# A change to a kernel

A Trainium2 kernel in Tile. Each change is traced through the code before it is run; then its result is given, and at the end why.

## The inputs

From the reference program:

~~~python
kernel_name = 'mk_conv_preact_d4_conv_nchw192_6d5073'
~~~

The reference program's inputs, by name, type and shape:

~~~text
x: float32 [2, 192, 96, 96]
L0_conv_w_reduce: float32 [180, 192]
L0_conv_b_reduce: float32 [180]
L0_conv_w_offset: float32 [360, 180]
L0_conv_b_offset: float32 [360]
L0_conv_w_dcnw: float32 [180, 180, 3, 3]
L0_conv_b_dcnw: float32 [180]
L0_conv_w_dcnh: float32 [180, 180, 3, 3]
L0_conv_b_dcnh: float32 [180]
L0_conv_w_expand: float32 [192, 180]
L0_conv_b_expand: float32 [192]
L0_conv_w_attn: float32 [2, 180]
L0_conv_b_attn: float32 [2]
L1_conv_merge_w: float32 [192, 192, 1, 1]
L1_conv_merge_b: float32 [192]
L2_conv_Wk: float32 [192, 192]
L2_conv_Wv: float32 [192, 192]
L2_conv_Wr: float32 [192, 192]
L2_conv_Wo: float32 [192, 192]
L2_conv_ln_g: float32 [192]
L2_conv_ln_b: float32 [192]
L2_conv_w_decay: float32 [192]
L2_conv_u: float32 [192]
L3_conv_W_in: float32 [768, 192]
L3_conv_conv_w: float32 [384, 1, 4]
L3_conv_conv_b: float32 [384]
L3_conv_W_x: float32 [44, 384]
L3_conv_W_dt: float32 [384, 12]
L3_conv_b_dt: float32 [384]
L3_conv_A_log: float32 [384, 16]
L3_conv_D: float32 [384]
L3_conv_W_out: float32 [192, 384]
~~~

## The kernel

This version passes the check below. Parts that the changes do not touch are left out, as marked.

~~~python
from contextlib import ExitStack
import concourse.bass as bass
from concourse import mybir
from concourse.masks import make_identity
F32 = mybir.dt.float32
I32 = mybir.dt.int32
AF = mybir.ActivationFunctionType
ALU = mybir.AluOpType
AX = mybir.AxisListType
PSUM = bass.MemoryType.PSUM
DRAM = bass.MemoryType.DRAM
B, C, H, W = 2, 192, 96, 96
HW = H * W
P = 128
CH = 96
CM, MH = 180, 90
G, CG, KK = 10, 18, 9
NS = 2 * G * KK
PITCH = 106
FRAME = 4
CW = 194
QW = 98
REACH = 2
PS = 4
WS = PS + 2 * REACH
WN = WS * WS
MIDDLE = (WS - 1) / 2
LT = P
TILES = ((8, 16), (4, 32), (32, 4))
STRIPS = 12
# ... lines 31 to 36 stand in the diff
EPS = 1e-5
DI, NST, DTR = 384, 16, 12
ND = DI // P
def rows_of(ap, n):
    return bass.AP(ap.tensor, ap.offset, [[0, n], [1, ap.size()]])
def halves(ap):
    return ap.rearrange("(k p) t -> p k t", k=2)
class Net:
    def __init__(self, tc, ctx, ins):
        self.tc, self.nc, self.ins = tc, tc.nc, ins
        nc = self.nc
        self.const = ctx.enter_context(tc.tile_pool(name="const", bufs=1))
        self.dram = ctx.enter_context(tc.tile_pool(name="dram", bufs=1, space=DRAM))
# ... lines 50 to 54 left out
    def load(self, name, shape, src=None, pool=None):
        t = (pool or self.const).tile(shape, F32, name=f"sb_{name}")
        self.nc.sync.dma_start(out=t, in_=self.ins[name] if src is None else src)
        return t
    def load_halves(self, name, n, pool=None):
        return self.load(name, [CH, 2, n], halves(self.ins[name]), pool)
    def new_stats(self, layer, b):
        return self.const.tile([CH, 2, N512, 6], F32, name=f"stats{layer}_{b}")
    def gn(self, layer, b, stats):
        nc, tc = self.nc, self.tc
        sc = self.const.tile([CH, 2], F32, name=f"gn_s{layer}_{b}")
        bi = self.const.tile([CH, 2], F32, name=f"gn_b{layer}_{b}")
        with tc.tile_pool(name=f"gn{layer}{b}", bufs=1) as sm, tc.tile_pool(
            name=f"gnp{layer}{b}", bufs=1, space=PSUM
        ) as ps:
            mv = sm.tile([CH, 2, 2], F32, name="mv")
            for k in range(2):
                nc.vector.bn_aggr(mv[:, k, :], stats[:, k].rearrange("p n s -> p (n s)"))
            pm = ps.tile([CH, 2], F32, name="pm")
            nc.tensor.matmul(pm, self.gmat, mv[:, :, 0], start=True, stop=True)
            mean = sm.tile([CH, 2], F32, name="mean")
            nc.vector.tensor_copy(mean, pm)
            d = sm.tile([CH, 2], F32, name="d")
            nc.vector.tensor_tensor(d, mv[:, :, 0], mean, ALU.subtract)
            nc.vector.tensor_tensor(d, d, d, ALU.mult)
            nc.vector.tensor_tensor(d, d, mv[:, :, 1], ALU.add)
            pv = ps.tile([CH, 2], F32, name="pv")
            nc.tensor.matmul(pv, self.gmat, d, start=True, stop=True)
            sd = sm.tile([CH, 2], F32, name="sd")
            nc.scalar.activation(sd, pv, AF.Sqrt, bias=self.eps[:CH])
            nc.vector.reciprocal(sc, sd)
            nc.vector.scalar_tensor_tensor(bi, mean, -1.0, sc, ALU.mult, ALU.mult)
        return sc, bi
    def normalize(self, out, x, params, k):
        sc, bi = params
# ... lines 90 to 116 stand in the diff
            xp_d, o_d, f_d, u_d, top = [], [], [], [], []
            for b in range(B):
                xp_d.append(self.dram.tile([PITCH, PITCH, CW], F32, name=f"xp_d{b}"))
                o_d.append(self.dram.tile([OB + HW + OA, 2 * NS], F32, name=f"o_d{b}"))
                f_d.append(self.dram.tile([2, CM, HW], F32, name=f"f_d{b}"))
                u_d.append(self.dram.tile([NT * LT, 2 * NS], F32, name=f"u_d{b}"))
                top.append(wp.tile([P, 8], F32, name=f"top{b}"))
            at_d = self.dram.tile([NT * LT, 4], F32, name="at_d")
# ... lines 125 to 138 stand in the diff
                    self.near0(0, xp_d[0], o_d[0], u_d[0], f_d[0], sums[0], far, top[0], con, aside)
                self.near0(1, xp_d[1], o_d[1], u_d[1], f_d[1], sums[1], far, top[1], con)
            for b in range(B):
                rv = nc.values_load(far[0:1, b : b + 1], min_val=0, max_val=1)
                with tc.If(rv > 0):
                    self.far0(b, xp_d[b], o_d[b], f_d[b], sums[b])
            we = ctx.enter_context(tc.tile_pool(name="we0", bufs=1))
            wex = self.load(
                "w_exp", [MH, 2, C], ins["w_exp"].rearrange("(k p) o -> p k o", k=2), we
            )
            bex = self.load("b_exp", [CH, 2], pool=we)
            wat = self.load(
                "w_attn", [MH, 2, 2], ins["w_attn"].rearrange("(k p) o -> p k o", k=2), we
            )
            bat = self.load("b_attn", [P, 2], rows_of(ins["b_attn"], P), we)
            for b in range(B):
# ... lines 155 to 157 left out
    def reduce_constants(self, wn, xp_d, o_d):
        nc, tc, ins = self.nc, self.tc, self.ins
        wall = wn.tile([CH, 2, CM + 2 * NS], F32, name="wall")
        bias = wn.tile([P, CM + 2 * NS], F32, name="bias")
        with tc.tile_pool(name="wr0", bufs=1) as wr, tc.tile_pool(
            name="wrp0", bufs=2, space=PSUM
        ) as ps:
            wred = self.load_halves("w_red", CM, wr)
            bred = self.load("b_red", [MH, 2], pool=wr)
            row = self.load("b_red_row", [P, CM], rows_of(ins["b_red_row"], P), wr)
            for k in range(2):
                nc.vector.tensor_copy(
                    wall[:, k, :CM].rearrange("p (e q c) -> p e q c", e=2, c=CG),
                    wred[:, k].rearrange("p (q e c) -> p e q c", e=2, c=CG),
                )
            nc.vector.tensor_copy(
                bias[:, :CM].rearrange("p (e q c) -> p e q c", e=2, c=CG),
                row.rearrange("p (q e c) -> p e q c", e=2, c=CG),
            )
            raw = self.load(
                "w_off", [MH, 2, 2 * NS], ins["w_off"].rearrange("(k p) o -> p k o", k=2), wr
            )
            woff = wr.tile([MH, 2, 2 * NS], F32, name="woff")
            for k in range(2):
                for a in range(2):
                    for cv in range(2):
                        nc.vector.tensor_copy(
                            woff[:, k].rearrange(
                                "p (t a q c e) -> p a c t q e", t=KK, a=2, c=2, e=2
                            )[:, a, cv],
                            raw[:, k].rearrange(
                                "p (a c q e t) -> p a c t q e", a=2, c=2, t=KK, e=2
                            )[:, a, cv],
                        )
            for k in range(2):
                back = wr.tile([MH, 2, CH], F32, name="back")
                for m in range(2):
                    pt = ps.tile([P, 2 * NS], F32, name="pt")
                    nc.tensor.transpose(
                        pt[:MH, :CH], wred[:, k, m * MH : (m + 1) * MH], self.ident[:CH, :CH]
                    )
                    nc.vector.tensor_copy(back[:, m], pt[:MH, :CH])
                pt = ps.tile([P, 2 * NS], F32, name="pt")
                for m in range(2):
                    nc.tensor.matmul(pt[:CH], back[:, m], woff[:, m], start=m == 0, stop=m == 1)
                nc.vector.tensor_copy(wall[:, k, CM:], pt[:CH])
            many = wr.tile([MH, 2, P], F32, name="many")
            nc.vector.tensor_copy(many, bred.unsqueeze(2).to_broadcast([MH, 2, P]))
            pt = ps.tile([P, 2 * NS], F32, name="pt")
            for m in range(2):
                nc.tensor.matmul(pt, many[:, m], woff[:, m], start=m == 0, stop=m == 1)
            nc.vector.tensor_copy(bias[:, CM:], pt)
# ... lines 210 to 230 left out
    def reduce0(self, x, gn, wall, bias, xp_d, o_d, sb, ps, name):
        nc = self.nc
        cut = (CM + 2 * NS) // 2
        for p0 in range(0, HW, P):
            xt = sb.tile([CH, 2, P], F32, name="xt")
            nc.sync.dma_start(out=xt, in_=halves(x)[:, :, p0 : p0 + P])
            xn = sb.tile([CH, 2, P], F32, name="xn")
            for k in range(2):
                self.normalize(xn[:, k], xt[:, k], gn, k)
            xk = sb.tile([P, CW + 2 * NS], F32, name="xk")
            nc.gpsimd.memset(xk[:, CM:CW], 0.0)
            for i in range(2):
                pr = ps.tile([P, 512], F32, name=name)
                for k in range(2):
                    nc.tensor.matmul(
                        pr[:, :cut],
                        xn[:, k],
                        wall[:, k, i * cut : (i + 1) * cut],
                        start=k == 0,
                        stop=k == 1,
                    )
                if i == 0:
                    nc.vector.tensor_tensor(xk[:, :CM], pr[:, :CM], bias[:, :CM], ALU.add)
                    nc.vector.tensor_tensor(
                        xk[:, CW : CW + cut - CM], pr[:, CM:cut], bias[:, CM:cut], ALU.add
                    )
                else:
                    nc.vector.tensor_tensor(
                        xk[:, CW + cut - CM :], pr[:, :cut], bias[:, cut:], ALU.add
                    )
            nc.scalar.dma_start(out=o_d[OB + p0 : OB + p0 + P], in_=xk[:, CW:])
            at = p0
            while at < p0 + P:
                y, x0 = at // W, at % W
                n = min(W - x0, p0 + P - at)
                nc.scalar.dma_start(
                    out=xp_d[FRAME + y, FRAME + x0 : FRAME + x0 + n], in_=xk[at - p0 : at - p0 + n, :CW]
                )
                at += n
            yield
    def near_constants(self, wn, at_d):
        nc, tc, ins = self.nc, self.tc, self.ins
        con = {}
        base = wn.tile([P, len(TILES), 2, NS], F32, name="base")
        with tc.tile_pool(name="pl0", bufs=1) as tmp:
            lane = tmp.tile([P, 1], F32, name="lane")
# ... lines 277 to 292 left out
            at = tmp.tile([P, len(TILES), 4], F32, name="at")
            inner = tmp.tile([P, 2], F32, name="inner")
            whole = tmp.tile([P, 1], F32, name="whole")
            for kind, (rows, columns) in enumerate(TILES):
                row, column = at[:, kind, 0:1], at[:, kind, 2:3]
                count(row, lane, columns, rows)
                nc.vector.scalar_tensor_tensor(
                    column, row, float(-columns), lane, ALU.mult, ALU.add
                )
                for a, (v, n) in enumerate(((row, rows), (column, columns))):
                    first = at[:, kind, 2 * a + 1 : 2 * a + 2]
# ... lines 304 to 308 left out
                for a in range(2):
                    for cv in range(2):
                        nc.vector.tensor_scalar(
                            base[:, kind, a].rearrange(
                                "p (q c t e) -> p c q t e", c=2, t=KK, e=2
                            )[:, cv],
                            raw.rearrange("p (a c q e t) -> p a c q t e", a=2, c=2, t=KK, e=2)[
# ... lines 316 to 322 left out
            nt = STRIPS * 6
            ramp(corner[:, 0, :nt], [[8, STRIPS], [0, 6]], -1)
            ramp(corner[:, 1, :nt], [[0, STRIPS], [16, 6]], -1)
            nc.vector.memset(corner[:, 0, nt : nt + 3], float(W - 1))
            ramp(corner[:, 1, nt : nt + 3], [[32, 3]], -1)
            ramp(corner[:, 0, nt + 3 :], [[32, 4]], -1)
            nc.vector.memset(corner[:, 1, nt + 3 :], float(W - 1))
            where = tmp.tile([P, NT, 4], F32, name="where")
            for kind, (t0, n) in enumerate(((0, nt), (nt, 3), (nt + 3, 4))):
                for a in range(2):
                    nc.vector.tensor_tensor(
                        where[:, t0 : t0 + n, 2 * a : 2 * a + 2],
                        at[:, kind, 2 * a : 2 * a + 2].unsqueeze(1).to_broadcast([P, n, 2]),
# ... lines 336 to 339 left out
        con["base"] = base
        step = wn.tile([P, WS], F32, name="step")
        for w in range(WS):
            nc.vector.memset(step[:, w : w + 1], float(w))
        con["step"] = step
        num = wn.tile([P, NS], F32, name="num")
        ramp(num, [[1, NS]], 1)
        con["num"] = num
        numt = wn.tile([P, NT], F32, name="numt")
        ramp(numt, [[256, NT]], 0)
        con["numt"] = numt
        ones = wn.tile([P, 1], F32, name="ones")
        nc.vector.memset(ones, 1.0)
        con["ones"] = ones
        mid = wn.tile([P, 1], F32, name="mid")
        nc.vector.memset(mid, -MIDDLE)
        con["mid"] = mid
# ... lines 357 to 376 stand in the diff
        nc.vector.memset(b2, 0.0)
# ... lines 378 to 386 stand in the diff
        nc, tc = self.nc, self.tc
        with ExitStack() as ctx:
# ... lines 389 to 395 stand in the diff
            rest = CM - P
            tot1 = s1.tile([P, 2, STRIPS + 1], F32, name="tot1")
# ... lines 398 to 406 stand in the diff
                if y0 + rows > H + PS:
                    rows = PS
                    nc.gpsimd.memset(raw, 0.0)
                for t in range(KK):
                    first = OB + (y0 + 1 - t // 3) * W + x0 + 1 - t % 3
                    nc.sync.dma_start(
                        out=raw[: rows * columns, t],
                        in_=bass.AP(
                            o_d.tensor,
                            o_d.offset + first * 2 * NS + t * (2 * NS // KK),
                            [[2 * NS * W, rows], [2 * NS, columns], [1, 2 * NS // KK]],
                        ),
                    )
                u = s4.tile([P, 2, NS], F32, name="u")
                nc.vector.tensor_tensor(
                    u.rearrange("p a (s t e) -> p t (a s) e", t=KK, e=2),
                    raw.rearrange("p t (s e) -> p t s e", e=2),
                    con["base"][:, kind].rearrange("p a (s t e) -> p t (a s) e", t=KK, e=2),
                    ALU.add,
                )
                nc.sync.dma_start(
                    out=u_d[tile * LT : (tile + 1) * LT], in_=u.rearrange("p a s -> p (a s)")
                )
                away = s1.tile([P, 2, NS], F32, name="away")
                nc.scalar.activation(away, u, AF.Abs, bias=con["mid"])
                out = s1.tile([P, NS], F32, name="out")
                nc.vector.tensor_tensor(out, away[:, 0], away[:, 1], ALU.max)
                nc.vector.scalar_tensor_tensor(
                    out, out, MIDDLE, con["num"], ALU.is_gt, ALU.mult
                )
                nc.vector.max(lst[:, tile], out)
                return u
            def hats(u, l, ng):
                n = ng * 4 * KK
                h = sb.tile([P, 2, 8 * KK, WS], F32, name="h")
                hs = h[:, :, :n]
                nc.vector.tensor_tensor(
                    hs,
                    u[:, :, 8 * KK * l : 8 * KK * l + n].unsqueeze(3).to_broadcast([P, 2, n, WS]),
                    con["step"].unsqueeze(1).unsqueeze(1).to_broadcast([P, 2, n, WS]),
                    ALU.subtract,
                )
                nc.scalar.activation(hs, hs, AF.Abs)
# ... lines 450 to 456 stand in the diff
                        nc.sync.dma_start(
                            out=xw[e * WN : (e + 1) * WN, i],
                            in_=xp_d[y : y + WS, x : x + WS, e * CM // 2 : e * CM // 2 + XW],
                        )
                return xw
            def weigh(h, g):
                n = 2 * KK
# ... lines 464 to 472 left out
                st = ss.tile([P, n, LT], F32, name="st")
                for q0 in range(0, n, 4):
                    m = min(4, n - q0)
                    pt = pst.tile([P, 4, LT], F32, name="pt")
                    for q in range(m):
                        nc.tensor.transpose(
                            pt[:, q],
                            sp[:, 2 * (q0 + q) : 2 * (q0 + q) + 2].rearrange("p e w -> p (e w)"),
                            self.ident,
# ... lines 482 to 489 stand in the diff
                n = 2 * KK if ng == 2 else KK
                i = 0
                while i < len(patches):
                    m = 1 if ng == 2 else min(3, len(patches) - i)
                    pv = psv.tile([P, 512], F32, name="pv")
                    for at, (win, r0, c0, nr, ncol, _, _) in enumerate(patches[i : i + m]):
                        w = n * nr * ncol
                        for q in range(4):
                            e = q % 2
                            pair, lane, s0 = (
                                (q // 2, q * 32, 0) if ng == 2 else (0, q // 2 * 64 + e * 32, q // 2 * KK)
                            )
                            g = 2 * l + pair
                            nc.tensor.matmul(
                                pv[lane : lane + 32, at * w : (at + 1) * w],
                                xw[e * WN : (e + 1) * WN, win, g * CG : g * CG + 32],
                                sts[pair][e * WN : (e + 1) * WN].rearrange(
                                    "p s (r c) -> p s r c", c=columns
                                )[:, s0 : s0 + n, r0 : r0 + nr, c0 : c0 + ncol],
                                start=True,
                                stop=True,
                                tile_position=(e * WN, lane),
                            )
                    for at, (_, _, _, nr, ncol, vr, vc) in enumerate(patches[i : i + m]):
                        w = n * nr * ncol
                        nc.scalar.copy(
                            val[:, :n, vr : vr + nr, vc : vc + ncol],
                            pv[:, at * w : (at + 1) * w].rearrange(
                                "p (s r c) -> p s r c", s=n, c=ncol
# ... lines 519 to 541 stand in the diff
                r0, n = lo - first, hi - lo
                for at, c in parts:
                    nc.vector.tensor_tensor(
                        fa[at, c, r0 : r0 + n, W:],
                        fa[at, c, r0 : r0 + n, W:],
                        ed[at, c, lo + 2 : hi + 2],
                        ALU.add,
                    )
                for c in range(3):
                    f = s1.tile([P, 8 * W], F32, name="f")
                    nc.scalar.activation(
# ... lines 553 to 555 left out
                        bias=con["b1"][:, c : c + 1] if c < 2 else con["b2"],
# ... lines 557 to 563 left out
                    for cv in range(2) if c == 2 else (c,):
                        at = slice(cv * 64, cv * 64 + rest) if c == 2 else slice(0, P)
# ... lines 566 to 568 left out
                            else f_d[cv, :P, lo * W : hi * W],
                            in_=f[at, : n * W],
                        )
            parts = [(slice(0, P), 0), (slice(0, P), 1)]
            parts += [(slice(cv * 64, cv * 64 + rest), 2) for cv in range(2)]
            fa = s1.tile([P, 3, 10, W + 4], F32, name="fa")
            nc.gpsimd.memset(fa, 0.0)
# ... lines 576 to 645 stand in the diff
                    else:
                        to = fa[at, c, : ny + 2, 48 * j : 48 * j + nx + 2]
# ... lines 648 to 653 stand in the diff
                nc.sync.dma_start(out=sums[c, :P].unsqueeze(1), in_=t1)
            t2 = s1.tile([P, 1], F32, name="t2")
            nc.vector.tensor_reduce(t2, tot2, AX.X, ALU.add)
            for cv in range(2):
                nc.sync.dma_start(
                    out=sums[cv, P:].unsqueeze(1), in_=t2[cv * 64 : cv * 64 + rest]
                )
            more = s1.tile([P, 2], F32, name="more")
            nc.vector.tensor_reduce(
                more[:, 0:1], lst[:, :, 7:8].rearrange("p n o -> p (n o)"), AX.X, ALU.max
            )
            some = sb.tile([P, 4 * KK, WN], F32, name="sp").rearrange("p s w -> p (s w)")
            some = some[:, : NT * 8].rearrange("p (n s) -> p n s", s=8)
            nc.vector.tensor_scalar(some, lst, 0.0, None, ALU.is_gt)
            nc.vector.tensor_tensor(
                lst, lst, con["numt"].unsqueeze(2).to_broadcast([P, NT, 8]), ALU.add
# ... lines 670 to 672 left out
            nc.vector.tensor_copy(more[:, 1:2], top[:, FEW : FEW + 1])
            for _ in steps:
                pass
            m1 = s1.tile([P, 1], F32, name="m1")
            nc.vector.tensor_reduce(m1, more, AX.X, ALU.max)
            pm = pst.tile([P, 512], F32, name="pt")
            nc.tensor.transpose(pm[0:1, :P], m1, self.ident)
            m2 = s1.tile([1, 1], F32, name="m2")
# ... lines 681 to 683 left out
            pm = pst.tile([P, 512], F32, name="pt")
            nc.tensor.matmul(pm[:, 0:1], con["one"], m2, start=True, stop=True)
            none = s1.tile([P, 1], F32, name="none")
            nc.vector.tensor_scalar(none, pm[:, 0:1], -1.0, 1.0, ALU.mult, ALU.add)
            nc.vector.tensor_scalar(top, top, none, None, ALU.mult)
    def far0(self, b, xp_d, o_d, f_d, sums_d):
        nc, tc, ins = self.nc, self.tc, self.ins
        S = G * KK
        with ExitStack() as ctx:
            wp = ctx.enter_context(tc.tile_pool(name=f"w0f{b}", bufs=1))
            sb = ctx.enter_context(tc.tile_pool(name=f"d0{b}", bufs=1))
            pst = ctx.enter_context(tc.tile_pool(name=f"d0t{b}", bufs=2, space=PSUM))
            psf = ctx.enter_context(tc.tile_pool(name=f"d0f{b}", bufs=2, space=PSUM))
            quad_d = self.dram.tile([QW * QW * G, 4 * CG], F32, name=f"quad_d{b}")
# ... lines 698 to 701 left out
            wd = wp.tile([P, 2, KCH, CM], F32, name="wd")
            full = (KCH - 1) * P
            for cv in range(2):
                src = ins["w_dcn"][cv]
                nc.sync.dma_start(
                    out=wd[:, cv, : KCH - 1, :],
                    in_=src[:full].rearrange("(i p) o -> p i o", p=P),
                )
                nc.sync.dma_start(
                    out=wd[: G * KK * CG - full, cv, KCH - 1, :], in_=src[full:]
                )
            bd = self.load("b_dcn", [MH, 2, 2], pool=wp)
            sums = wp.tile([MH, 2, 2], F32, name="sums")
            nc.vector.memset(sums, 0.0)
            corner = FRAME - 1
            with tc.For_i(0, QW, 1) as y:
                q = sb.tile([QW, 4, 2, G // 2, CG], F32, name="q")
                for i in range(2):
                    nc.sync.dma_start(
                        out=q[:, 2 * i : 2 * i + 2].rearrange("x j e q c -> x j (e q c)"),
                        in_=bass.AP(
                            xp_d.tensor,
                            xp_d.offset + ((i + corner) * PITCH + corner) * CW + y * (PITCH * CW),
# ... lines 725 to 734 left out
            with tc.For_i(0, HW // P, 1) as ti:
# ... lines 736 to 768 left out
                wt = sb.tile([P, 2, 2, NS], F32, name="wt")
# ... lines 770 to 782 left out
                for cv in range(2):
# ... lines 784 to 800 left out
                    val = sb.tile([P, S, CG], F32, name="val")
# ... lines 802 to 804 left out
                    size = [min(P, S * CG - i * P) for i in range(KCH)]
                    for i0 in range(0, KCH, 4):
                        pt = pst.tile([P, 4, P], F32, name="pt")
# ... lines 808 to 843 left out
    def missed0(self, b, few, sm, sb):
# ... lines 845 to 847 left out
        def new(shape=(), dt=F32):
# ... lines 849 to 889 left out
        lane = sm.tile([P, 1], F32, name="lane")
# ... lines 891 to 899 left out
        pair, rest = split(s, 4 * KK)
        cv, rest = split(rest, 2 * KK)
        tap, odd = split(rest, 2)
        ky, kx = split(tap, 3)
# ... lines 904 to 921 left out
        spot, weight, inside, at = None, [], [], []
# ... lines 923 to 937 left out
        got = sm.tile([P, FEW, 4, CW], F32, name="got")
# ... lines 939 to 998 left out
    def expand0(self, b, x, out, f_d, sums, few, wex, bex, wat, bat, new):
        nc, tc = self.nc, self.tc
        T = 512
        with tc.tile_pool(name=f"e0{b}", bufs=3) as sb, tc.tile_pool(
            name=f"e0s{b}", bufs=1
        ) as sm, tc.tile_pool(name=f"e0p{b}", bufs=4, space=PSUM) as ps, tc.tile_pool(
            name=f"e0q{b}", bufs=1, space=PSUM
        ) as pa:
# ... lines 1007 to 1044 left out
            at = sm.tile([P, 2], F32, name="at")
# ... lines 1046 to 1072 left out
            for n in range(HW // T):
                cols = slice(n * T, (n + 1) * T)
# ... lines 1075 to 1080 left out
                xt = sb.tile([CH, 2, T], F32, name="xt")
# ... lines 1082 to 1117 left out
    def layer1(self, x, out, stats):
        nc, tc = self.nc, self.tc
        R = 16
        T = R * W
        new = [self.new_stats(2, b) for b in range(B)]
        gns = [self.gn(1, b, stats[b]) for b in range(B)]
        with tc.tile_pool(name="w1", bufs=1) as wp, tc.tile_pool(
            name="l1", bufs=2
        ) as sb, tc.tile_pool(name="l1p", bufs=4, space=PSUM) as ps:
            wm = self.load_halves("w_merge", C, wp)
            bm = self.load("b_merge", [CH, 2], pool=wp)
            for b in range(B):
                for r in range(0, H, R):
                    lo, hi = max(r - 1, 0), min(r + R + 1, H)
                    i0, n = lo - (r - 1), hi - lo
                    xt = sb.tile([CH, 2, R + 2, W], F32, name="xt")
# ... lines 1134 to 1165 left out
                    for i in range(T // 512):
                        cols = slice(i * 512, (i + 1) * 512)
# ... lines 1168 to 1192 left out
    def layer2(self, x, out, stats):
        nc, tc, ins = self.nc, self.tc, self.ins
        T = 512
        NC = HW // T
        HP = P // 2
        new = [self.new_stats(3, b) for b in range(B)]
        gns = [self.gn(2, b, stats[b]) for b in range(B)]
        with ExitStack() as ctx:
            wp = ctx.enter_context(tc.tile_pool(name="w2", bufs=1))
            sb = ctx.enter_context(tc.tile_pool(name="l2", bufs=2))
            ss = ctx.enter_context(tc.tile_pool(name="l2s", bufs=3))
# ... lines 1204 to 1208 left out
            def packed(name):
                t = wp.tile([P, 2], F32, name=f"p_{name}")
                src = ins[name]
# ... lines 1212 to 1240 left out
            def centered(put, h):
                for g in range(3):
                    pt = pm.tile([P, T], F32, name="pm")
                    n = h(g)[0].shape[-1]
                    for to, b in parts(g):
                        src = [(slice(0, P), b), (slice(b * HP, (b + 1) * HP), 2)]
                        for i, (at, k) in enumerate(src):
                            same = k == g
                            nc.tensor.matmul(
# ... lines 1250 to 1254 left out
                                tile_position=(at.start, to.start),
# ... lines 1256 to 1262 left out
            for m in range(2):
                pt = pm.tile([P, T], F32, name="pm")
                cols = slice(m * CH, (m + 1) * CH)
# ... lines 1266 to 1278 left out
            def project(wt, g, xn, pool, name):
                pe = pool.tile([P, T], F32, name=name)
                for to, b in parts(g):
                    cols = slice(0, P) if g < 2 else slice(P, C)
                    for k in range(2):
                        nc.tensor.matmul(
# ... lines 1285 to 1289 left out
                            tile_position=(0, to.start),
                        )
                return pe
            def wkv(g, xn, back, last):
# ... lines 1294 to 1323 left out
                b2 = weight(ss, "b2", -1.0, w)
# ... lines 1325 to 1345 left out
            def load(c):
                xts, xns = [], []
                for b in range(B):
                    xt = sb.tile([CH, 2, T], F32, name=f"xt{b}")
# ... lines 1350 to 1356 left out
            last = [None] * 3
# ... lines 1358 to 1363 left out
            last = [None] * 3
            for c in reversed(range(NC)):
                xt, xn = load(c)
# ... lines 1367 to 1396 left out
                for b in range(B):
                    yo = sb.tile([CH, 2, T], F32, name="yo")
                    at = slice(b * HP, (b + 1) * HP)
                    for m in range(2):
                        cols = slice(m * CH, (m + 1) * CH)
                        pt = pm.tile([P, T], F32, name="pm")
                        nc.tensor.matmul(pt[:CH], wo[:, 0, cols], h[:, b], start=True, stop=False)
                        nc.tensor.matmul(
# ... lines 1405 to 1409 left out
                            tile_position=(at.start, 0),
# ... lines 1411 to 1419 left out
    def layer3(self, x, out, stats):
        nc, tc, ins = self.nc, self.tc, self.ins
        T = 512
        NC = HW // T
        NBC = 2 * NST
        gns = [self.gn(3, b, stats[b]) for b in range(B)]
        with ExitStack() as ctx:
            wp = ctx.enter_context(tc.tile_pool(name="w3", bufs=1))
            sb = ctx.enter_context(tc.tile_pool(name="l3", bufs=2))
            s1 = ctx.enter_context(tc.tile_pool(name="l3s", bufs=1))
            sc = ctx.enter_context(tc.tile_pool(name="l3c", bufs=4))
            dr = ctx.enter_context(tc.tile_pool(name="l3d", bufs=2, space=DRAM))
            ps = ctx.enter_context(tc.tile_pool(name="l3p", bufs=1, space=PSUM))
# ... lines 1433 to 1439 left out
            src = ins["w_x"].rearrange("(d p) o -> p d o", p=P)
# ... lines 1441 to 1450 left out
            b2 = self.load("b_dt", [P, ND], pool=wp)
# ... lines 1452 to 1459 left out
            def prepare(b, c):
                xt = sb.tile([CH, 2, T], F32, name="xt")
# ... lines 1462 to 1465 left out
                us = sb.tile([P, ND, T], F32, name="us")
# ... lines 1467 to 1520 left out
            def scan(c, n, got, acc):
                _, us, _, xd, br, dl, du = got
# ... lines 1523 to 1540 left out
            def finish(b, c, got, acc):
                xt, us, zs = got[:3]
                y = s1.tile([P, ND, T], F32, name="y")
                for d in range(ND):
                    nc.vector.scalar_tensor_tensor(
                        y[:, d], us[:, d], dsk[:, d : d + 1], acc[d], ALU.mult, ALU.add
                    )
                    nc.gpsimd.tensor_tensor(y[:, d], y[:, d], zs[:, d], ALU.mult)
                for m in range(2):
                    pe = ps.tile([P, T], F32, name="pe")
                    for d in range(ND):
                        nc.tensor.matmul(
                            pe[:CH],
                            w_out[:, d, m * CH : (m + 1) * CH],
                            y[:, d],
                            start=d == 0,
                            stop=d == ND - 1,
                        )
                    nc.vector.tensor_tensor(xt[:, m], pe[:CH], xt[:, m], ALU.add)
                nc.sync.dma_start(out=halves(out[b])[:, :, c * T : (c + 1) * T], in_=xt)
            steps = [(b, c) for b in range(B) for c in range(NC)]
            got = prepare(*steps[0])
            for s, (b, c) in enumerate(steps):
# ... lines 1564 to 1570 left out
                got = then
def network(tc, ins, out):
    with ExitStack() as ctx:
# ... lines 1574 to 1576 left out
        stats = net.layer0(x, xs[0])
        stats = net.layer1(xs[0], xs[1], stats)
        stats = net.layer2(xs[1], xs[2], stats)
        net.layer3(xs[2], out, stats)
def arrays_of(inputs):
# ... lines 1582 to 1589 left out
    got = {
# ... lines 1591 to 1648 left out
~~~

## The check

Each version is built for the chip and then run in the instruction-level simulator with its race detector on. The run must end, and the outputs must be finite and agree with the reference within bounds. A version can fail by a data race, a semaphore race, a deadlock, NaN or inf, wrong values, a read of memory that it has not written, or a refusal by the build. The simulator fills memory that was never written with NaN and refuses most reads of bytes that still belong to an earlier tile. Tile gives a tile its slot at its first write; tiles of one tag take their slots in the order in which the code first writes them, while other ready work may be reordered; a deadlock over slots is found when the kernel is built.

## Change 1, to the kernel above

~~~diff
--- before.py
+++ after.py
@@ -31,6 +31,7 @@
 NT = STRIPS * 6 + 3 + 4
 XW = 104
 OB, OA = 194, 388
+MAIN = 7
 FEW = 4
 N512 = HW // 512
 KCH = -(-G * KK * CG // P)
@@ -90,27 +91,21 @@
         self.nc.vector.tensor_scalar(
             out, x, sc[:, k : k + 1], bi[:, k : k + 1], ALU.mult, ALU.add
         )
-    def stats_of(self, src, layer):
+    def stats_of(self, src, layer, b):
         nc, tc = self.nc, self.tc
-        out = []
-        with tc.tile_pool(name=f"st{layer}", bufs=3) as sb:
-            for b in range(B):
-                stats = self.new_stats(layer, b)
-                for n in range(0, N512, 3):
-                    xt = sb.tile([CH, 2, 3 * 512], F32, name="xt")
-                    nc.sync.dma_start(
-                        out=xt, in_=halves(src[b])[:, :, n * 512 : (n + 3) * 512]
-                    )
-                    for i in range(3):
-                        for k in range(2):
-                            nc.vector.bn_stats(
-                                stats[:, k, n + i, :], xt[:, k, i * 512 : (i + 1) * 512]
-                            )
-                out.append(stats)
-        return out
+        stats = self.new_stats(layer, b)
+        with tc.tile_pool(name=f"st{layer}{b}", bufs=4) as sb:
+            for n in range(0, N512, 3):
+                xt = sb.tile([CH, 2, 3 * 512], F32, name="xt")
+                nc.sync.dma_start(out=xt, in_=halves(src[b])[:, :, n * 512 : (n + 3) * 512])
+                for i in range(3):
+                    for k in range(2):
+                        nc.vector.bn_stats(
+                            stats[:, k, n + i, :], xt[:, k, i * 512 : (i + 1) * 512]
+                        )
+        return stats
     def layer0(self, x, out):
         nc, tc, ins = self.nc, self.tc, self.ins
-        stats = self.stats_of(x, 0)
         new = [self.new_stats(1, b) for b in range(B)]
         with ExitStack() as ctx:
             wp = ctx.enter_context(tc.tile_pool(name="w0", bufs=1))
@@ -125,14 +120,14 @@
             far = wp.tile([1, B], I32, name="far")
             sums = [self.dram.tile([2, CM], F32, name=f"sums_d{b}") for b in range(B)]
             with tc.tile_pool(name="wn0", bufs=1) as wn:
+                gns = [self.gn(0, 0, self.stats_of(x, 0, 0))]
                 wall, bias = self.reduce_constants(wn, xp_d, o_d)
-                gns = [self.gn(0, 0, stats[0])]
                 with tc.tile_pool(name="r0", bufs=4) as sb, tc.tile_pool(
                     name="r0p", bufs=3, space=PSUM
                 ) as ps:
                     for _ in self.reduce0(x[0], gns[0], wall, bias, xp_d[0], o_d[0], sb, ps, "pr"):
                         pass
-                gns.append(self.gn(0, 1, stats[1]))
+                gns.append(self.gn(0, 1, self.stats_of(x, 0, 1)))
                 con = self.near_constants(wn, at_d)
                 with tc.tile_pool(name="r1", bufs=2) as sb:
                     aside = (x[1], gns[1], wall, bias, xp_d[1], o_d[1], sb)
@@ -357,20 +352,16 @@
         one = wn.tile([1, P], F32, name="one")
         nc.vector.memset(one, 1.0)
         con["one"] = one
-        wd = wn.tile([P, 2, KK, 2, CM], F32, name="wd")
+        wd = wn.tile([MAIN * CG, 2, KK, CM], F32, name="wd")
         wl = wn.tile([P, KK, CM], F32, name="wl")
-        nc.gpsimd.memset(wd, 0.0)
         nc.gpsimd.memset(wl, 0.0)
         for cv in range(2):
             src = ins["w_dcn"][cv].rearrange("(g t c) o -> g c t o", g=G, t=KK)
             for g in range(G):
-                at = g % 4 * 32
-                if g < 8:
-                    dst = wd[at : at + CG, cv, :, g // 4, :]
-                else:
-                    at += cv * 64
-                    dst = wl[at : at + CG]
-                nc.sync.dma_start(out=dst, in_=src[g])
+                at = g * CG if g < MAIN else cv * 64 + (g - MAIN) * CG
+                nc.gpsimd.dma_start(
+                    out=wd[at : at + CG, cv] if g < MAIN else wl[at : at + CG], in_=src[g]
+                )
         con["wd"], con["wl"] = wd, wl
         b1 = wn.tile([P, 2], F32, name="b1")
         b2 = wn.tile([P, 1], F32, name="b2")
@@ -378,9 +369,9 @@
         rest = CM - P
         for cv in range(2):
             src = ins["b_dcn"][:, cv]
-            nc.sync.dma_start(out=b1[:MH, cv : cv + 1], in_=src[:, 0:1])
-            nc.sync.dma_start(out=b1[MH:, cv : cv + 1], in_=src[: P - MH, 1:2])
-            nc.sync.dma_start(out=b2[cv * 64 : cv * 64 + rest], in_=src[P - MH :, 1:2])
+            nc.gpsimd.dma_start(out=b1[:MH, cv : cv + 1], in_=src[:, 0:1])
+            nc.gpsimd.dma_start(out=b1[MH:, cv : cv + 1], in_=src[: P - MH, 1:2])
+            nc.gpsimd.dma_start(out=b2[cv * 64 : cv * 64 + rest], in_=src[P - MH :, 1:2])
         con["b1"], con["b2"] = b1, b2
         return con
     def near0(self, b, xp_d, o_d, u_d, f_d, sums, far, top, con, aside=None):
@@ -389,7 +380,7 @@
             sb = ctx.enter_context(tc.tile_pool(name=f"n0{b}", bufs=2))
             s1 = ctx.enter_context(tc.tile_pool(name=f"n0s{b}", bufs=1))
             ss = ctx.enter_context(tc.tile_pool(name=f"n0t{b}", bufs=3))
-            s4 = ctx.enter_context(tc.tile_pool(name=f"n0u{b}", bufs=7))
+            s4 = ctx.enter_context(tc.tile_pool(name=f"n0u{b}", bufs=3))
             pst = ctx.enter_context(tc.tile_pool(name=f"n0q{b}", bufs=3, space=PSUM))
             psv = ctx.enter_context(tc.tile_pool(name=f"n0w{b}", bufs=2, space=PSUM))
             psf = ctx.enter_context(tc.tile_pool(name=f"n0f{b}", bufs=1, space=PSUM))
@@ -398,9 +389,6 @@
             tot2 = s1.tile([P, STRIPS + 1], F32, name="tot2")
             lst = s1.tile([P, NT, 8], F32, name="lst")
             origin = FRAME - REACH
-            def shifted(ap, t, c0, ny, nx):
-                ky, kx = t // 3, t % 3
-                return ap[..., 2 - ky : 2 - ky + ny, c0 + 2 - kx : c0 + 2 - kx + nx]
             def positions(kind, tile, y0, x0):
                 rows, columns = TILES[kind]
                 raw = sb.tile([P, KK, 2 * NS // KK], F32, name="raw")
@@ -450,7 +438,7 @@
                 nc.scalar.activation(hs, hs, AF.Relu, bias=con["ones"], scale=-1.0)
                 return h
             def windows(corners):
-                xw = sb.tile([P, 25, XW], F32, name="xw")
+                xw = sb.tile([P, 8, XW], F32, name="xw")
                 for i, (y, x) in enumerate(corners):
                     y, x = y + origin, x + origin
                     for e in range(2):
@@ -482,8 +470,12 @@
                         )
                     nc.scalar.copy(st[:, q0 : q0 + m], pt[:, :m])
                 return st
-            def sample(val, u, xw, l, kind, patches):
+            def sample(u, xw, l, kind, size, patches):
                 ng = 2 if l < 2 else 1
+                val = sb.tile([P, 2 * KK * LT], F32, name="val")
+                val = val[:, : 2 * KK * size[0] * size[1]].rearrange(
+                    "p (s r c) -> p s r c", r=size[0], c=size[1]
+                )
                 h = hats(u, l, ng)
                 sts = [weigh(h, g) for g in range(ng)]
                 columns = TILES[kind][1]
@@ -519,23 +511,55 @@
                             ),
                         )
                     i += m
-            def convolve(pfs, l, val, ny, nx):
-                for m in range(2):
-                    cols = slice(0, P) if m == 0 else slice(P, CM)
-                    for t in range(KK):
-                        for cv in range(2):
-                            to = pfs[cv] if m == 0 else pfs[2][cv * 64 : cv * 64 + rest]
-                            at = slice(cv * 64, cv * 64 + 64) if l == 2 else slice(0, P)
-                            wt = con["wl"][at, t] if l == 2 else con["wd"][:, cv, t, l]
-                            nc.tensor.matmul(
-                                shifted(to, t, 0, ny, nx),
-                                wt[:, cols],
-                                val[at, t if l == 2 else cv * KK + t, :ny, :nx],
-                                start=l == 0 and t == 0,
-                                stop=l == 2 and t == KK - 1,
-                                skip_group_check=True,
-                                tile_position=(at.start, m * cv * 64),
-                            )
+                return val
+            def gathered(main, more, l, val, at):
+                n = val.shape[2] * val.shape[3]
+                val = val.rearrange("p s r c -> p s (r c)")
+                for q in range(4):
+                    g = 4 * l + q
+                    if g < MAIN:
+                        nc.sync.dma_start(
+                            out=main[g * CG : (g + 1) * CG, :, at : at + n],
+                            in_=val[q * 32 : q * 32 + CG],
+                        )
+                        continue
+                    for cv in range(2) if l < 2 else (q // 2,):
+                        e = g - MAIN if l < 2 else q % 2 + 1
+                        lane = cv * 64 + e * CG
+                        s0 = cv * KK if l < 2 else 0
+                        nc.sync.dma_start(
+                            out=more[lane : lane + CG, :, at : at + n],
+                            in_=val[q * 32 : q * 32 + CG, s0 : s0 + KK],
+                        )
+            def convolve(pfs, main, more, kind):
+                for l in range(2):
+                    for m in range(2):
+                        cols = slice(0, P) if m == 0 else slice(P, CM)
+                        for t in range(KK):
+                            ky, kx = 2 - t // 3, 2 - t % 3
+                            for cv in range(2):
+                                to = pfs[cv] if m == 0 else pfs[2][cv * 64 : cv * 64 + rest]
+                                if kind == 0:
+                                    to = to[:, ky : ky + 8, kx : kx + 48].rearrange(
+                                        "p y (e x) -> p e y x", x=16
+                                    )
+                                elif kind == 1:
+                                    to = to[:, ky : ky + 2, kx : kx + 96].rearrange(
+                                        "p y (e x) -> p e y x", x=32
+                                    )
+                                else:
+                                    to = to[:, ky : ky + H + 2, kx : kx + 2]
+                                at = slice(cv * 64, cv * 64 + 64) if l else slice(0, MAIN * CG)
+                                wt = con["wl"][at, t] if l else con["wd"][:, cv, t]
+                                nc.tensor.matmul(
+                                    to,
+                                    wt[:, cols],
+                                    more[at, t] if l else main[:, cv * KK + t],
+                                    start=l == 0 and t == 0,
+                                    stop=l == 1 and t == KK - 1,
+                                    skip_group_check=True,
+                                    tile_position=(at.start, m * cv * 64),
+                                )
             def done(i, fa, ed):
                 first = 8 * i - 2
                 lo, hi = max(first, 0), min(first + 8, H)
@@ -576,70 +600,41 @@
             ed = s1.tile([P, 3, H + 4, 4], F32, name="ed")
             nt = STRIPS * 6
             def plan(kind, i, j):
-                tiles, corners = [], []
-                if kind == 2:
-                    for m in range(4):
-                        patches = []
-                        for a in range(8 if m < 3 else 1):
-                            y = 32 * m + 4 * a
-                            patches.append((len(corners), 4 * a, 0, 4 if y < 96 else 2, 2, y, 0))
-                            corners.append((y - 1, W - 1))
-                        tiles.append((nt + 3 + m, patches))
-                    return tiles, corners, (H + 2, 2)
+                tiles = []
                 rows, columns = TILES[kind]
-                for e in range(3):
-                    patches = []
-                    for a in range(8):
+                for e in range(4 if kind == 2 else 3):
+                    patches, corners = [], []
+                    for a in range(8 if kind < 2 or e < 3 else 1):
                         r, c = a // (columns // 4) * 4, a % (columns // 4) * 4
-                        x = (48 * j if kind == 0 else 0) + columns * e + c
-                        y = 8 * i + r if kind == 0 else W
+                        y = (8 * i, W, 32 * e)[kind] + r
+                        x = (48 * j + 16 * e, 32 * e, W)[kind] + c
                         patches.append(
-                            (
-                                len(corners),
-                                r,
-                                c,
-                                4 if kind == 0 else 2,
-                                4,
-                                r,
-                                columns * e + c,
-                            )
+                            (a, r, c, min(4, H + 2 - y), min(4, W + 2 - x), r, c)
                         )
                         corners.append((y - 1, x - 1))
-                    tiles.append((6 * i + 3 * j + e if kind == 0 else nt + e, patches))
-                return tiles, corners, (8, 48) if kind == 0 else (2, 96)
-            def ahead(kind, i, j):
-                tiles, corners, size = plan(kind, i, j)
-                xw = windows(corners)
-                us = [
-                    positions(kind, tile, *corners[patches[0][0]]) for tile, patches in tiles
-                ]
-                return xw, us, tiles, size
-            chunks = [(2, 0, 0)]
-            chunks += [(0, i, j) for i in range(STRIPS) for j in range(2)] + [(1, STRIPS, 0)]
-            got = ahead(*chunks[0])
-            steps = self.reduce0(*aside, pst, "pt") if aside else iter(())
-            for n, (kind, i, j) in enumerate(chunks):
-                xw, us, tiles, (ny, nx) = got
+                    size = (
+                        min(rows, H + 2 - corners[0][0] - 1),
+                        min(columns, W + 2 - corners[0][1] - 1),
+                    )
+                    tiles.append(
+                        ((6 * i + 3 * j + e, nt + e, nt + 3 + e)[kind], corners, size, patches)
+                    )
+                return tiles
+            def ahead(kind, tile):
+                number, corners = tile[:2]
+                return windows(corners), positions(kind, number, *corners[0])
+            def finish(kind, i, j, main, more):
                 if i and j == 0:
                     nc.gpsimd.tensor_copy(fa[:, :, :2], fa[:, :, 8:])
                     nc.gpsimd.memset(fa[:, :, 2:], 0.0)
+                ny, nx = ((8, 48), (2, 96), (H + 2, 2))[kind]
                 pfs = [
                     psf.tile([P, 512], F32, name=f"pf{c}")[:, : (ny + 2) * (nx + 2)].rearrange(
                         "p (y x) -> p y x", x=nx + 2
                     )
                     for c in range(3)
                 ]
-                for l in range(3):
-                    val = s1.tile([P, 2 * KK * 8 * 48], F32, name="val")
-                    val = val[:, : 2 * KK * ny * nx].rearrange(
-                        "p (s y x) -> p s y x", y=ny, x=nx
-                    )
-                    for (tile, patches), u in zip(tiles, us):
-                        sample(val, u, xw, l, kind, patches)
-                    next(steps, None)
-                    if l == 1 and n + 1 < len(chunks):
-                        got = ahead(*chunks[n + 1])
-                    convolve(pfs, l, val, ny, nx)
+                convolve(pfs, main, more, kind)
                 for at, c in parts:
                     if kind == 2:
                         nc.vector.tensor_copy(ed[at, c], pfs[c][at])
@@ -648,6 +643,34 @@
                         nc.vector.tensor_tensor(to, to, pfs[c][at], ALU.add)
                 if kind == 1 or j:
                     done(i, fa, ed)
+            chunks = [(2, 0, 0)]
+            chunks += [(0, i, j) for i in range(STRIPS) for j in range(2)] + [(1, STRIPS, 0)]
+            work = [(chunk, e, tile) for chunk in chunks for e, tile in enumerate(plan(*chunk))]
+            got = ahead(work[0][0][0], work[0][2])
+            steps = self.reduce0(*aside, pst, "pt") if aside else iter(())
+            last = None
+            for n, (chunk, e, tile) in enumerate(work):
+                xw, u = got
+                kind = chunk[0]
+                size, patches = tile[2:]
+                if e == 0:
+                    before, offset = last, 0
+                    main = s1.tile([MAIN * CG, 2 * KK * 3 * LT], F32, name="main")
+                    more = s1.tile([P, KK * 3 * LT], F32, name="more")
+                    all_ = (3 * LT, 3 * 64, 2 * (H + 2))[kind]
+                    main = main[:, : 2 * KK * all_].rearrange("p (s n) -> p s n", n=all_)
+                    more = more[:, : KK * all_].rearrange("p (s n) -> p s n", n=all_)
+                    last = (*chunk, main, more)
+                for l in range(3):
+                    val = sample(u, xw, l, kind, size, patches)
+                    if l == 0 and e == 0 and before:
+                        finish(*before)
+                    gathered(main, more, l, val, offset)
+                    if l == 1 and n + 1 < len(work):
+                        got = ahead(work[n + 1][0][0], work[n + 1][2])
+                offset += size[0] * size[1]
+                next(steps, None)
+            finish(*last)
             for c in range(2):
                 t1 = s1.tile([P, 1], F32, name="t1")
                 nc.vector.tensor_reduce(t1, tot1[:, c], AX.X, ALU.add)
~~~

### Trace

1. The diff, hunk by hunk.
 - `MAIN = 7` is new.
 - `stats_of` takes `b`, uses pool `st{layer}{b}` with four slots of `xt`, and returns one stats tile. `layer0` calls it inside each `gn`.
 - `wd` becomes `[126, 2, 9, 180]`, with no memset. `wl` keeps its memset. Its loads, and those of `b1`/`b2`, move to `nc.gpsimd`.
 - Pool `n0u` drops from 7 slots to 3, and `shifted` is gone.
 - `xw` shrinks from 25 windows to 8.
 - `sample` makes its own `val` (pool `sb`, two slots) and returns it.
 - `gathered` is new: DMAs from `val` into `main` and `more`.
 - `convolve` contracts `main` (126 rows) and `more` (64-row halves) into `pf0` to `pf2`.
 - `plan`, `ahead` and `finish` work per tile; `main` and `more` come from `s1` (one slot each).

2. Statistics. Does `xt` at four slots fit? Each is 2*1536*4 = 12288 bytes, 49152 in all, and the pool closes before the large pools of `near0` open. `gn(0, 0, ...)` evaluates its argument first, so the bn_stats calls precede bn_aggr in the code. 18 chunks of 512 in trips of 3 fill `n` 0 to 17. This closes.

3. Weights. `wd` has no memset: are all 126 rows written? For g = 0..6 rows `g*18` to `g*18+17` are loaded for each cv, which makes 0..125. `wl` is memset, then for g = 7, 8, 9 rows `cv*64 + 0/18/36` get 18 each: rows 0..53 and 64..117 carry weights, and rows 54..63 and 118..127 stay zero. Issuing the loads from GpSimd needs no cast or transpose and is legal.

4. Space in `near0`. `main` adds 18*384*4 = 27648, `more` 9*384*4 - 32 = 13792 (its tag in `s1` already held a 32-byte slot), and two `val` slots 18432. Removed are the old `val` 27648, 2*17*104*4 = 14144 from `xw`, 4*1440 = 5760 from `u`, and 12960 from `wd`. The net is 640 bytes less, so no new pressure.

5. PSUM. `pt` has 3 slots, `pv` 2, and `pf0`..`pf2` one each: 8 banks, unchanged. The flags are `start=l == 0 and t == 0`, and the two cv groups in `pf2` sit at partitions 0 and 64, in different quadrants. The Trainium skill's PSUM page says such groups are independent. Closed.

6. `plan` by hand. Chunk (2,0,0), e = 0: y = 0, x = 96, corners (-1, 95) on; size = (min(32, 98), min(4, 2)) = (32, 2), giving 64 columns. e = 3: one corner at (95, 95), size (2, 2), 4 columns. The total 3*64+4 = 196 equals `2 * (H + 2)`. Middle chunk kind 0: 8 by 16 = 128, three times, 384. Last chunk kind 1: y = 96, rows min(4, 2) = 2, 64 each, 192. The offsets cover `all_` exactly, in order e, r, c, which is what `"p y (e x) -> p e y x"` expects. At most eight windows are used.

7. Slots. Could `main` at one slot deadlock? A new `main` is first written by `gathered` at e = 0, l = 0, and `finish(*before)`, the last reader of the old one, is written in the code before that. `ahead` at l = 1 takes the second `xw` slot while l = 2 still uses the first, and `u` has three slots. `val` is read by its DMAs, then its slot returns. The calls form no cycle. `reduce0` for batch 1 has 72 yields and there are 4+72+3 = 79 tiles, so it ends.

8. Who writes `main`? For l = 0, q = 0..3 gives g = 0..3; for l = 1, q = 0..2 gives g = 4..6; each DMA fills 18 rows and all 18 samples. Rows 0..125 are complete over all columns by chunk end, and `main[:, cv * KK + t]` reads only those. Closed.

9. Who writes `more`? Case l = 1, q = 3: g = 7, so `for cv in range(2)`, `e = 0`, `lane = cv * 64`: rows 0..17 and 64..81. Case l = 2: q = 0 gives g = 8, cv 0, e 1, rows 18..35; q = 1 gives rows 36..53; q = 2 gives rows 82..99; q = 3 gives rows 100..117. The source lanes `q * 32` match the lanes of `sample` for ng = 1. So the written rows are 0..53 and 64..117.

10. Who reads `more`? In `convolve`, `at = slice(cv * 64, cv * 64 + 64) if l else ...`, and the moving operand is `more[at, t]`: rows 0..63 and 64..127. Rows 54..63 and 118..127 are read. Is there a memset? `more = s1.tile([P, KK * 3 * LT], F32, name="more")` is followed by `all_`, the two reshapes and `last = ...`; that hunk is printed whole, and the only writer is `gathered`. `fa` and `wl` have memsets; `more` has none.

11. Does the zero in `wl` hide it? The zero weight rows meet NaN in the moving operand, and 0 times NaN is NaN in the sum over rows, so every output column would be spoilt. If the slot lies over bytes of the closed `r0` or `wr0` pools, the read meets an earlier tile's bytes and is refused. In the previous version `val[at, ...]` was read over 64 rows too, but `nc.scalar.copy(val[:, :n, ...])` wrote all 128 lanes there, since each matmul wrote 32 lanes; the new copy by 18 rows leaves the gap.

12. When is it met? The first `finish` runs at the first tile of chunk 1 on batch 0, l = 1, m = 0, t = 0, cv = 0: `more[0:64, 0]`, with rows 54..63 unwritten. This holds on every schedule, since no instruction writes those rows.

13. Other places. A flat moving operand with a four-dimensional output has equal counts (384 = 3*8*16, 192 = 3*2*32, 196 = 98*2). `finish(*before)` receives kind, i, j, main and more. `done` for kind 1 gets i = 12 as before. Nothing earlier fails.

14. Weighing. One certain fault stands: ten rows in each half of `more` are read by the TensorE matmul without any write. The build has no visible reason to refuse, so the simulator should meet this read in the first `convolve`, before any output exists. NaN in the result is the other face of the same fault. The forecast is a read of memory never written.

Verdict before the run: it reads memory that it has not written, or goes out of bounds (chance of passing: 4 in 100).

### Result

The version read memory that it had not written, or went out of bounds.

~~~text
RuntimeError: Attempt to read data for sbuf tensor more_2018 (id: 297) accessed memory that's partially uninitialized
~~~

## Trying a fix

Steps 9, 10 and 12 found this: `more_2018` is tile `more`, read over 64 rows per half while 54 are written. One repair is to keep rows 54..63 and 118..127 out of the contraction; narrowing `at` to `(G - MAIN) * CG` rows trims weights and data together, without a memset.

~~~diff
--- before.py
+++ after.py
@@ -550,5 +550,5 @@
                                 else:
                                     to = to[:, ky : ky + H + 2, kx : kx + 2]
-                                at = slice(cv * 64, cv * 64 + 64) if l else slice(0, MAIN * CG)
+                                at = slice(cv * 64, cv * 64 + (G - MAIN) * CG) if l else slice(0, MAIN * CG)
                                 wt = con["wl"][at, t] if l else con["wd"][:, cv, t]
                                 nc.tensor.matmul(
~~~

The matmul now reads rows 0..53 and 64..117, exactly those that `gathered` fills, and the dropped weight rows were zero. No tile, slot or write is added. The new risk is a 54-row contraction at `tile_position` row 64, but the 126-row one at row 0 already built. A wrong value or race behind the first fault remains possible, though the counts of columns and the order of slots agree. Chance of passing: 85 in 100.

The patched version passed the check.

The run confirms that the build and the simulator take a 54-row contraction at `tile_position` row 64, and that the outputs agree with the reference; the patched version was not run on a chip. The patch cures the fault, adds no order and gives up no part of the change. The memset of `wl` now covers rows that no matmul reads, so it is no longer needed for them.

## Why change 1 failed

The rule that decides the case is the check's: a plain matmul's read of memory that the version has not written fails it, whatever weight the bytes meet. Before the change 64 rows were read too, but `nc.scalar.copy(val[:, :n, ...` wrote all 128 lanes.

On a chip `wl`'s memset zeros make stale finite values add nothing, while stale NaN or inf bits would spoil the sums.

The trace in hindsight. Steps 9 and 10 decided it, and step 12 placed the first read correctly. Step 1 is wrong in one clause: only `ahead` works per tile, while `plan` lists the tiles of a chunk and `finish` runs once per chunk, as step 12 has it. Step 13 calls the output four-dimensional for all three kinds, but the one of 98*2 has three dimensions. Neither slip touches the verdict. Recounted: the space net of 640 bytes less (59872 added, 60512 removed), 79 tiles against 72 yields, and 64 columns three times plus 4 for the 196 of the edge chunk. The clause in step 11 about bytes of the closed `r0` or `wr0` pools is conditional on placement; the message speaks of uninitialized memory, and the verdict does not need that clause. The pass of the patched version settles, in the simulator, the doubts on slots, PSUM flags and operand shapes in steps 5 to 8 and 13.

To carry over. When a tile once filled by a full-width copy is instead packed by narrower DMAs, compare the rows those DMAs write with the row slice each matmul reads; zero weight rows do not make an unwritten moving row a legal read.
